# A change to a kernel

A Trainium2 kernel in raw Bass. Each change is traced through the code before it is run; then its result is given, and at the end why.

## The inputs

From the reference program:

~~~python
kernel_name = 'mk_xattn_ffn_d1_seqx_r8_71bc03'
~~~

The reference program's inputs, by name, type and shape:

~~~text
x: float32 [16, 128, 128]
ctx_1024: float32 [16, 128, 128]
L0_xattn_Wq: float32 [8, 64]
L0_xattn_bq: float32 [64]
L0_xattn_Wk: float32 [8, 64]
L0_xattn_bk: float32 [64]
L0_xattn_Wv: float32 [8, 64]
L0_xattn_bv: float32 [64]
L0_xattn_Wo: float32 [1024, 128]
L0_xattn_bo: float32 [128]
L0_ffn_router_w: float32 [128, 8]
L0_ffn_wv: float32 [8, 128, 512]
L0_ffn_sv: float32 [8, 1, 512]
L0_ffn_w: float32 [8, 128, 512]
L0_ffn_s: float32 [8, 1, 512]
L0_ffn_w1: float32 [8, 512, 128]
L0_ffn_s1: float32 [8, 1, 128]
~~~

## The kernel

This version passes the check below. Parts that the changes do not touch are left out, as marked.

~~~python
from contextlib import ExitStack
import concourse.bass as bass
from concourse import mybir
ALU = mybir.AluOpType
ACT = mybir.ActivationFunctionType
AX_X = mybir.AxisListType.X
F32 = mybir.dt.float32
I32 = mybir.dt.int32
U32 = mybir.dt.uint32
P = 128
NT = 16
G = 4
NG = NT // G
# ... lines 14 to 19 left out
TOP = 2
ROWW = P + 2
TOKENS = NT * P
REGION = TOKENS + P
TILES = (TOP * TOKENS + E * (P - 1)) // P
SPARE = TOP * G
assert SPARE >= TILES - TOP * TOKENS // P
EARLY_G = NG // 2
EARLY = -(-(TOP * TOKENS * EARLY_G // NG - E * (P - 1)) // P)
LEFT = TILES - EARLY
assert REGION % P == 0
ROWS = E * REGION + SPARE * P
NOWHERE = 1 << 20
XB = 12
EPS = 1e-5
SCALE = DK ** -0.5
def xattn_moe_kernel(nc, x, ctx, Wq, bq, Wk, bk, Wv, bv, Wo, bo, router_w, wv, sv, w, s, w1, s1, out):
    stack = ExitStack()
    with stack:
        def sb(name, shape, dt=F32):
            return stack.enter_context(nc.sbuf_tensor(name, shape, dt))
        def sem(name):
            return stack.enter_context(nc.semaphore(name))
# ... lines 43 to 55 left out
        r_sum, r_inv, place = in_bank7(G), in_bank7(G), in_bank7(TOP, G)
        routed = nc.dram_tensor("routed", [ROWS, ROWW], F32, kind="Internal").ap()
        expert_out = nc.dram_tensor("expert_out", [TOP * TOKENS, P], F32, kind="Internal").ap()
        ident = sb("ident", [P, P])
        ones = sb("ones", [P, P])
        before = sb("before", [P, P])
# ... lines 62 to 113 left out
        rows_of = [sb(f"rows{b}", [P, G, TOP, ROWW]) for b in range(3)]
        dest = sb("dest", [P, NT, TOP])
        gates_of = [sb(f"gates{b}", [P, G, TOP]) for b in range(3)]
# ... lines 117 to 120 left out
        r2 = sb("r2", [P, G, E + TOP])
        r3 = sb("r3", [P, G, E + TOP])
        pick = sb("pick", [P, TOP, G, E])
        picked_of = [sb(f"picked{b}", [P, E, G + 1]) for b in range(2)]
        runs = sb("runs", [P, E, G + 1])
        slot_of = sb("slot_of", [P, TOP, G, E])
        pos_of = [sb(f"pos{b}", [P, TOP, G], I32) for b in range(3)]
# ... lines 128 to 147 left out
        xs = sb("xs", [P, XB, ROWW])
# ... lines 149 to 151 left out
        yo = sb("yo", [P, XB, P])
# ... lines 153 to 161 left out
        ld_small, ld_wo, ld_bo, ld_router, ld_sv = (sem(n) for n in (
            "ld_small", "ld_wo", "ld_bo", "ld_router", "ld_sv"))
        ld_x = [sem(f"ld_x{g}") for g in range(NG)]
        ld_ctx = [sem(f"ld_ctx{g}") for g in range(NG)]
        ld_wv, ld_wg, ld_gs, ld_w1, ld_s1 = (sem(n) for n in ("ld_wv", "ld_wg", "ld_gs", "ld_w1", "ld_s1"))
        pool_set = sem("pool_set")
        setup_pe, setup_dve, setup_step = sem("setup_pe"), sem("setup_dve"), sem("setup_step")
        ln1_mv, ln1_rstd, ln1_shift = sem("ln1_mv"), sem("ln1_rstd"), sem("ln1_shift")
        ln1_eps, ln1_centre = sem("ln1_eps"), sem("ln1_centre")
        ln1_stats = sem("ln1_stats")
        ctx_turned = sem("ctx_turned")
        xn_ready, xnT_psum, xnT_ready = sem("xn_ready"), sem("xnT_psum"), sem("xnT_ready")
        q_psum, qk_ready = sem("q_psum"), sem("qk_ready")
        sT_psum, sT_ready = sem("sT_psum"), sem("sT_ready")
        s_psum, max_ready, s_shifted = sem("s_psum"), sem("max_ready"), sem("s_shifted")
        p_ready, sum_ready, inv_ready, p_normed = (sem(n) for n in ("p_ready", "sum_ready", "inv_ready", "p_normed"))
        pv_pool, pv_dve = sem("pv_pool"), sem("pv_dve")
        zT_psum, zT_ready, o_psum, x2_ready = (sem(n) for n in ("zT_psum", "zT_ready", "o_psum", "x2_ready"))
        sv_ready = sem("sv_ready")
        st2_ready, w1_scaled = sem("st2_ready"), sem("w1_scaled")
        mv2_ready, eps2_ready, rstd2_ready, centre2_ready, shift2_ready = (
            sem(n) for n in ("mv2_ready", "eps2_ready", "rstd2_ready", "centre2_ready", "shift2_ready"))
        xn2_ready, carry_ready, meta_ready = sem("xn2_ready"), sem("carry_ready"), sem("meta_ready")
        rows_ready, xn2T_psum, xn2T_ready, logits_psum = (
            sem(n) for n in ("rows_ready", "xn2T_psum", "xn2T_ready", "logits_psum"))
# ... lines 187 to 193 stand in the diff
        xs_loaded = [sem(f"xs_loaded{b}") for b in range(XB)]
        y_sent = [sem(f"y_sent{b}") for b in range(XB)]
        xsT_psum, xsT_ready, gate_psum, val_psum = (
            sem(n) for n in ("xsT_psum", "xsT_ready", "gate_psum", "val_psum"))
        g_tile_ready, v_tile_ready = sem("g_tile_ready"), sem("v_tile_ready")
        act_ready, hid_ready, y_psum, yo_ready = (sem(n) for n in ("act_ready", "hid_ready", "y_psum", "yo_ready"))
        CHUNKS = [(0, 4), (4, 4), (8, 4), (12, 3), (15, 1)]
        got_rows = [sem(f"got_rows{n}") for n in range(len(CHUNKS))]
        pair_sum, fin_ready, stored = sem("pair_sum"), sem("fin_ready"), sem("stored")
        POOL_SET, EPS_SET = 17, 8
        SHARE = E * FC // (G * (NG - 2))
        AHEAD = 2
        POOL_KEYS = 11
        NORM, LOGITS, PLACES = 6, 7, 8
# ... lines 208 to 214 stand in the diff
                return None
            return t, (AHEAD + j - lag) % 2
        def quarter_of(j, lag):
            return (AHEAD + j - lag) % G
        def q_bank(b):
            return bank[1 + 4 * b]
        def group_at(g, j, lag):
            if (AHEAD + j - lag) % G:
                return None
            n = g + (AHEAD + j - lag) // G
            return None if isinstance(n, int) and not 0 <= n < NG else (n,)
# ... lines 226 to 232 left out
            return (0, 1, 0, 2)[n]
        def second_on(t):
            return not isinstance(t, int) or t >= 2
        def first_on(t):
            return not isinstance(t, int) or t >= 1
        STEADY = range(-G, NT - AHEAD)
        def got_of(t0, many):
            return got[t0 // G][:, t0 % G * TOP * P:(t0 % G + many) * TOP * P].rearrange("p (t n) -> p t n", t=many)
        def values(eng, t, b, g0, g1):
            many = g1 - g0
            keys = ctx_sb[:, t, :].rearrange("p (g i) -> p g i", g=H)
# ... lines 244 to 250 stand in the diff
            for k in range(first, XB):
                ffn(0, k)
            with eng.Fori(1, full) as i:
                for k in range(XB):
                    ffn(i, k)
            for k in range(2):
                ffn(full, k)
        def y_bank(t, c):
            return bank[5] if isinstance(t, int) and t == 1 else bank[5 + c % 2]
        def ffn_tile(i, k, ahead, stages):
            if ahead not in stages:
                return None
            c = 1 + k + ahead
            if isinstance(i, int) and not 0 <= i * XB + c < TILES:
                return None
            return i * XB + c, c, i
        def uses(i, c):
            return i + (c // XB + 1)
# ... lines 269 to 272 left out
        with nc.Block() as block:
            @block.sync
            def _(sp):
                at = [slice(g * G, g * G + G) for g in range(NG)]
                x_t, ctx_t = x.rearrange("t p d -> p t d"), ctx.rearrange("t p d -> p t d")
                sp.dma_start(x_sb[:, at[0], :], x_t[:, at[0], :]).then_inc(ld_x[0], 16)
                for to, frm in SMALL[1::2]:
                    sp.dma_start(to, frm).then_inc(ld_small, 16)
                sp.dma_start(ctx_sb[:, at[0], :], ctx_t[:, at[0], :]).then_inc(ld_ctx[0], 16)
                for g in range(1, NG):
                    sp.dma_start(x_sb[:, at[g], :], x_t[:, at[g], :]).then_inc(ld_x[g], 16)
                for g in range(1, NG):
                    sp.dma_start(ctx_sb[:, at[g], :], ctx_t[:, at[g], :]).then_inc(ld_ctx[g], 16)
                sp.wait_ge(ld_ctx[NG - 1], 16)
                sp.dma_start(g_sb[:, :].rearrange("p (e f) -> p e f", e=E), w.rearrange("e d f -> d e f")).then_inc(ld_wg, 16)
                sp.dma_start(g_scale[:, :], s.rearrange("e a f -> (e a f)").partition_broadcast(P)).then_inc(ld_gs, 16)
                sp.dma_start(w1_sb[:, :].rearrange("p (e c n) -> p e c n", e=E, c=FC),
                             w1.rearrange("e (c p) n -> p e c n", p=P)).then_inc(ld_w1, 16)
                sp.dma_start(v_sb[:, :].rearrange("p (e f) -> p e f", e=E), wv.rearrange("e d f -> d e f")).then_inc(ld_wv, 16)
                sp.wait_ge(pool_set, POOL_SET)
                sp.wait_ge(setup_pe, 3)
                sp.dma_start(s1_sb[:, :], s1.rearrange("e a n -> (e a n)").partition_broadcast(P)).then_inc(ld_s1, 16)
                def load(i, c):
                    if not (isinstance(i, int) and i == 0):
                        sp.wait_ge(y_sent[c], 16 * i)
                    r0 = sp.value_load(row_off[0:1, bass.ds(i * XB + c, 1)], min_val=0, max_val=ROWS - P)
                    sp.dma_start(xs[:, c, :], routed[bass.ds(r0, P), :]).then_inc(xs_loaded[c], 16)
                blocks = routed[0:E * REGION, :].rearrange("(e q) w -> e q w", e=E)
                for n in range(NG):
                    rows = blocks[:, n * G * P:(n + 1) * G * P, :].rearrange("e (p r) w -> p e (r w)", p=P)
                    sp.dma_start(rows, pad_rows[:, :, :].rearrange("p r w -> p (r w)").unsqueeze(1).to_broadcast([P, E, G * ROWW])).then_inc(
# ... lines 304 to 310 stand in the diff
                for n in range(NG):
# ... lines 312 to 318 stand in the diff
                with sp.Fori(1, whole) as i:
                    for c in range(XB):
                        load(i, c)
                for c in range(TILES - whole * XB):
                    load(whole, c)
                for b in range(XB):
                    sp.wait_ge(y_sent[b], 16 * len(range(b, TILES, XB)))
                pairs = expert_out.rearrange("(t p k) d -> p t (k d)", p=P, k=TOP)
                out_rows = out.rearrange("t p d -> p t d")
                for n, (t0, many) in enumerate(CHUNKS):
                    sp.dma_start(got_of(t0, many), pairs[:, t0:t0 + many, :]).then_inc(got_rows[n], 16)
                for n, (t0, many) in enumerate(CHUNKS):
                    sp.wait_ge(fin_ready, n + 1)
                    sp.dma_start(out_rows[:, t0:t0 + many, :], x_sb[:, t0:t0 + many, :]).then_inc(stored, 16)
                sp.wait_ge(stored, 16 * len(CHUNKS))
            @block.gpsimd
            def _(pool):
                last_row, last_dest = pool.to_reg(ROWS - 1), pool.to_reg(TOP * TOKENS - 1)
# ... lines 337 to 359 left out
                built(pool.iota(dest[:, :, :], pattern=[[TOP * P, NT], [1, TOP]], base=0, channel_multiplier=TOP,
# ... lines 361 to 383 left out
                    pool.tensor_tensor(shift[:, at], ones[:, at], vtmp[:, at], ALU.subtract).then_inc(ln1_shift, 1)
                def second_rstd(n, first=0, end=G, done=None):
                    done = n + 1 if done is None else done
                    at, of = slice(n * G + first, n * G + end), slice(first, end)
                    pool.wait_ge(mv2_ready, n * G + end)
                    pool.tensor_tensor(vtmp2[:, of], mv2[:, at, 1], eps[:, of], ALU.add).then_inc(eps2_ready, 1)
                    pool.wait_ge(eps2_ready, done)
                    pool.tensor_tensor(rstd2[:, of], vtmp2[:, of], minus_half[:, of], ALU.pow).then_inc(rstd2_ready, 1)
                    pool.tensor_tensor(centre2[:, of], mv2[:, at, 0], minus_one[:, of], ALU.mult).then_inc(centre2_ready, 1)
                    pool.wait_ge(rstd2_ready, done)
# ... lines 394 to 401 stand in the diff
                        if t % G == 0:
                            pool.wait_ge(ld_ctx[t // G], 16)
                        pool.wait_ge(p_normed, t + 1)
# ... lines 405 to 415 stand in the diff
                        pool.wait_ge(rows_ready, (n + 2) * TOP)
                        pool.wait_ge(meta_ready, (n + 1) * 2)
# ... lines 418 to 430 stand in the diff
                second_rstd(NG - 1, G - 1, G, NG + 1)
                scatters(NG - 2, 0, G * TOP)
# ... lines 433 to 440 stand in the diff
                        in_=yo[:, t % XB, :], in_offset=None,
                        bounds_check=last_dest, oob_is_err=False).then_inc(y_sent[t % XB], 16)
            @block.scalar
            def _(act):
                act.sem_inc(xn2T_ready, 1)
                act.sem_inc(rows_ready, TOP)
                for to, frm in SMALL[0::2]:
                    act.dma_start(to, frm).then_inc(ld_small, 16)
                act.wait_ge(pool_set, EPS_SET)
                nc.scalar.activation(pause_act[:, :], eps[:, 0:1], ACT.Identity)
# ... lines 451 to 457 left out
                    nc.scalar.copy(ctx_ig[:, at, :, :],
                                   ctx_sb[:, at, :].rearrange("p t (h i) -> p t i h", h=H)).then_inc(ctx_turned, 1)
                def load_gelu():
                    nc.scalar.activation(pause_act[:, :], eps[:, 0:1], ACT.Gelu_apprx_tanh)
                def step(g, j):
                    if a := tile_at(g, j, 1):
                        exponentials(a[0])
                    if a := tile_at(g, j, 3):
                        residual(a[0])
                    if a := group_at(g, j, LOGITS):
# ... lines 468 to 475 stand in the diff
                        if first_on(t):
                            act.wait_ge(s_psum, t)
                        nc.scalar.copy(scoresT[:, :, :].rearrange("p c t -> p (c t)"),
                                       bank[2][:, 0:2 * P]).then_inc(sT_ready, 1)
                    for n, turns in enumerate(((-1, 0), (-1, 3), (0, 0), (0, 1))):
                        if (g, j) == turns:
                            turn(n)
                    if a := group_at(g, j, LOGITS):
                        turned(a[0])
                        if inner(g):
                            value_scales(g, j)
                    if a := group_at(g, j, PLACES):
                        logits_exponentials(a[0])
                        rows_but_gates(a[0])
                    if (g, j) == (0, G - 1):
                        act.wait_ge(ld_w1, 16)
                        act.wait_ge(sv_ready, 1)
                    if a := tile_at(g, j, -2):
                        t, b = a
                        act.wait_ge(xnT_psum, t + 1)
                        if t >= G:
                            act.wait_ge(s_psum, t - (G - 1))
                        nc.scalar.copy(xnT[:, quarter_of(j, -2), :], bank[0][:, 0:P]).then_inc(xnT_ready, 1)
                    if a := tile_at(g, j, 2):
# ... lines 500 to 505 stand in the diff
                        chunk = w1_sb[:, c * P:c * P + P]
                        nc.scalar.activation(chunk, chunk, ACT.Copy, scale=sv_col[:, c:c + 1]).then_inc(w1_scaled, 1)
                def first_normed(t):
                    if t % G == 0:
                        act.wait_ge(ln1_shift, t // G + 1)
                    if second_on(t):
                        act.wait_ge(xnT_psum, t - 1)
                    nc.scalar.activation(xn[:, t % 2, :], x_sb[:, t, :], ACT.Identity, scale=rstd[:, t:t + 1],
                                         bias=shift[:, t:t + 1]).then_inc(xn_ready, 1)
                def z_turned(t):
# ... lines 516 to 522 left out
                def gates_in(n):
                    rows, gates = rows_of[set_of(n)], gates_of[set_of(n)]
                    act.wait_ge(gates_ready, n + 1)
                    nc.scalar.copy(rows[:, :, :, P + 1], gates[:, :, :]).then_inc(meta_ready, 1)
# ... lines 527 to 532 left out
                def normed(n, first=0, end=G, done=None):
                    act.wait_ge(shift2_ready, n + 1 if done is None else done)
                    act.wait_ge(rows_ready, (n + 1) * TOP)
                    act.wait_ge(xn2T_psum, n + 1)
                    for m in range(first, end):
                        t = n * G + m
                        nc.scalar.activation(xn2[:, m, :], x_sb[:, t, :], ACT.Identity, scale=rstd2[:, m:m + 1],
                                             bias=shift2[:, m:m + 1]).then_inc(xn2_ready, 1)
                def turned(n):
                    act.wait_ge(xn2T_psum, n + 2)
                    act.wait_ge(logits_psum, n + 1)
                    nc.scalar.copy(xn2T[:, :, :].rearrange("p t n -> p (t n)"), bank[6][:, :]).then_inc(xn2T_ready, 1)
                def rows_but_gates(n):
                    act.wait_ge(xn2_ready, n * G + G)
# ... lines 547 to 553 stand in the diff
                def logits_exponentials(n):
                    act.wait_ge(logits_shifted, n + 1)
                    nc.scalar.activation(r3[:, :, :], r2[:, :, :], ACT.Exp).then_inc(logits_exp, 1)
                def value_weights(t, c):
                    if isinstance(t, int) and t == 0:
                        act.wait_ge(early_ready, 1)
                        act.wait_ge(ld_wv, 16)
                    if isinstance(t, int) and t == EARLY:
                        act.wait_ge(table_ready, 1)
                    at = act.value_load(w_off[0:1, bass.ds(t, 1)], min_val=0, max_val=(E - 1) * F)
                    if second_on(t):
                        act.wait_ge(val_psum, t - 1)
                    nc.scalar.copy(v_tile[:, c % 2, :], v_sb[:, bass.ds(at, F)]).then_inc(v_tile_ready, 1)
# ... lines 567 to 569 left out
                def gelu(t, c):
                    act.wait_ge(gate_psum, t + 1)
                    if second_on(t):
                        act.wait_ge(hid_ready, t - 1)
                    nc.scalar.activation(act_sb[:, c % 2, :], bank[1 + c % 2][:, :],
                                         ACT.Gelu_apprx_tanh).then_inc(act_ready, 1)
                def ffn(i, k):
                    if a := ffn_tile(i, k, 2, (2,)):
                        value_weights(*a[:2])
                        rows_turned(*a[:2])
                    if a := ffn_tile(i, k, 1, (1,)):
                        gelu(*a[:2])
                first_normed(0)
                for t in STEADY:
                    step(t // G, t % G)
                exponentials(NT - 1)
                residual(NT - 3)
                z_turned(NT - 2)
# ... lines 588 to 599 stand in the diff
                normed(NG - 1, 0, G - 1, NG)
                normed(NG - 1, G - 1, G, NG + 1)
                value_weights(2, 2)
                gelu(1, 1)
                rows_turned(2, 2)
                turned(NG - 1)
# ... lines 606 to 618 stand in the diff
                value_weights(6, 6)
                rows_turned(6, 6)
                gelu(5, 5)
                ffn_steps(act, ffn, 4)
            @block.tensor
            def _(pe):
                pe.sem_inc(logits_psum, 1)
                pe.sem_inc(xn2T_psum, 1)
                def keep_warm(many):
                    for _ in range(many):
                        nc.tensor.matmul(bank[7][:, 0:P], ident[:, :], ident[:, :], start=True, stop=True)
                def fill(many):
                    for _ in range(many):
# ... lines 632 to 658 left out
                def step(g, j):
# ... lines 660 to 693 left out
                    if a := group_at(g, j, LOGITS):
# ... lines 695 to 701 left out
                    if a := group_at(g, j, PLACES):
                        places(a[0])
# ... lines 704 to 712 left out
                    if a := group_at(g, j, LOGITS):
# ... lines 714 to 716 left out
                    if t_now == EARLY_TABLE:
                        counts(EARLY_G)
# ... lines 719 to 749 left out
                def router_product(n):
                    pe.wait_ge(xn2T_ready, n + 2)
                    pe.wait_ge(pos_ready, n + 1)
                    if n == EARLY_G:
# ... lines 754 to 758 left out
                def places(n):
                    pe.wait_ge(picked_ready, n + 1)
                    rank = bank[7][:, 64:64 + G * E]
                    nc.tensor.matmul(rank, before[:, :], picked_at(n), start=True, stop=False)
                    nc.tensor.matmul(rank, ones[:, :], runs[:, :, 0:G].rearrange("p e t -> p t e"),
                                     start=False, stop=True).then_inc(rank_psum, 1)
                def counts(groups):
                    pe.wait_ge(carry_ready, groups)
                    pe.wait_ge(pos_ready, groups + 1)
                    nc.tensor.matmul(bank[7][:, 128:128 + E], ones[:, :], carry_at(groups), start=True, stop=True).then_inc(counts_psum, 1)
# ... lines 769 to 773 left out
                def turn_rows(t, c, r):
                    pe.wait_ge(xs_loaded[c % XB], uses(r, c) * 16)
                    if first_on(t):
                        pe.wait_ge(xsT_ready, t)
                    nc.tensor.transpose(bank[0][:, 0:P], xs[:, c % XB, 0:P], ident[:, :]).then_inc(xsT_psum, 1)
# ... lines 779 to 810 left out
                def ffn(i, k):
                    if a := ffn_tile(i, k, 2, (2,)):
                        turn_rows(*a)
                    if a := ffn_tile(i, k, 1, (1,)):
                        products(*a[:2], ahead=k + 1 < XB)
                    if a := ffn_tile(i, k, 0, (0,)):
                        down(*a[:2])
                for t in STEADY:
                    step(t // G, t % G)
                value_sum(NT - 2)
                output_sum(NT - 2)
# ... lines 822 to 830 stand in the diff
                down(0, 0)
                router_product(NG - 1)
                turn_rows(3, 3, 0)
                products(2, 2)
                places(NG - 1)
# ... lines 836 to 843 stand in the diff
                products(5, 5)
                turn_rows(6, 6, 0)
                down(4, 4)
                ffn_steps(pe, ffn, 4)
            @block.vector
            def _(dve):
                v = nc.vector
                chain = [0]
                def small(ins):
                    chain[0] += 1
                    ins.then_inc(setup_step, 1)
# ... lines 855 to 902 left out
                def step(g, j):
# ... lines 904 to 910 left out
                        v.tensor_tensor(qk[:, b, :, :].rearrange("p i (h g) -> p i h g", h=H),
                                        q_bank(b)[:, 0:P].rearrange("p (i h) -> p i h", i=HD).unsqueeze(3).to_broadcast([P, HD, H, H]),
                                        ctx_ig[:, t, :, :].unsqueeze(2).to_broadcast([P, HD, H, H]),
                                        ALU.mult).then_inc(qk_ready, 1)
                    if a := tile_at(g, j, 1):
                        if a[0] == 0:
                            projection_parts()
                            for n in range(2, NG):
                                statistics(n)
                        maximum(a[0])
                        if a[0] == 1:
# ... lines 922 to 935 stand in the diff
                    b = t % 2
                    dve.wait_ge(s_psum, t + 1)
                    scores = bank[3][:, 0:H * H].rearrange("p (h g) -> p h g", h=H)
                    v.tensor_reduce(neg_max[:, b, :], scores, AX_X, ALU.max, negate=True).then_inc(max_ready, 1)
                    dve.wait_ge(max_ready, t + 1)
                    if second_on(t):
                        dve.wait_ge(p_ready, t - 1)
                    v.tensor_tensor(shifted[:, b, :, :], scores,
                                    neg_max[:, b, :].unsqueeze(2).to_broadcast([P, H, H]), ALU.add).then_inc(s_shifted, 1)
                def value_share(t, first=POOL_KEYS, end=H):
# ... lines 946 to 958 left out
                def second_statistics(t):
                    dve.wait_ge(x2_ready, t + 1)
                    v.bn_stats(stats2[:, t % G, :], x_sb[:, t, :]).then_inc(st2_ready, 1)
                    dve.wait_ge(st2_ready, t + 1)
                    v.memset(pause_dve[:, 0:1], 0.0)
                    v.bn_aggr(mv2[:, t, :], stats2[:, t % G, :]).then_inc(mv2_ready, 1)
                def wide(x):
                    return x.unsqueeze(2).to_broadcast
                def choices(n):
                    logits = bank[7][:, 0:G * E].rearrange("p (t e) -> p t e", t=G)
                    dve.wait_ge(logits_psum, n + 2)
                    v.memset(pause_dve[:, 1:2], 0.0)
                    for m in range(G):
                        v.max(top8[:, m, :], logits[:, m, :]).then_inc(route_step, 1)
                    dve.wait_ge(route_step, n * CHAIN + 4)
                    v.tensor_copy(best, top8[:, :, 0]).then_inc(route_step, 1)
                    v.tensor_tensor(r2[:, :, 0:E], logits, wide(top8[:, :, 0])([P, G, E]), ALU.subtract)
                    dve.wait_ge(route_step, n * CHAIN + 5)
                    v.tensor_tensor(r2[:, :, E:], top8[:, :, 0:TOP], wide(best)([P, G, TOP]),
                                    ALU.subtract).then_inc(logits_shifted, 1)
                    for m in range(G):
                        v.max_index(order[:, m, :], top8[:, m, :], logits[:, m, :]).then_inc(route_step, 1)
                    dve.wait_ge(route_step, n * CHAIN + 9)
                    v.tensor_tensor(pick[:, :, :, :], expert_col.unsqueeze(1).to_broadcast([P, TOP, G, E]),
                                    order[:, :, 0:TOP].rearrange("p t k -> p k t").unsqueeze(3).to_broadcast([P, TOP, G, E]),
                                    ALU.is_equal).then_inc(route_step, 1)
                    dve.wait_ge(route_step, n * CHAIN + 10)
                    v.tensor_reduce(picked_at(n), pick[:, :, :, :].rearrange("p k t e -> p t e k"),
                                    AX_X, ALU.add).then_inc(route_step, 1)
                    dve.wait_ge(route_step, n * CHAIN + 11)
                    v.tensor_tensor_scan(runs[:, :, :].rearrange("p e t -> p (e t)"),
                                         keep[:, :, :].rearrange("p e t -> p (e t)"),
                                         picked_of[n % 2][:, :, :].rearrange("p e t -> p (e t)"),
                                         0.0, ALU.mult, ALU.add).then_inc(picked_ready, 1)
                    v.tensor_reduce(carry_at(n + 1), picked_of[n % 2][:, :, :], AX_X, ALU.add).then_inc(carry_ready, 1)
# ... lines 994 to 1000 stand in the diff
                    rank = bank[7][:, 64:64 + G * E].rearrange("p (t e) -> p t e", t=G)
                    v.tensor_tensor(slot_of[:, :, :, :], pick[:, :, :, :],
                                    rank.unsqueeze(1).to_broadcast([P, TOP, G, E]), ALU.mult).then_inc(route_step, 1)
                    dve.wait_ge(route_step, n * CHAIN + 12)
                    v.reciprocal(r_inv, r_sum).then_inc(route_step, 1)
                    dve.wait_ge(route_step, n * CHAIN + 14)
                    v.tensor_reduce(place, slot_of[:, :, :, :], AX_X, ALU.add).then_inc(route_step, 1)
                    v.tensor_tensor(gates[:, :, :], r3[:, :, E:], wide(r_inv)([P, G, TOP]), ALU.mult).then_inc(gates_ready, 1)
                    dve.wait_ge(route_step, n * CHAIN + 15)
                    v.tensor_copy(pos[:, :, :], place).then_inc(pos_ready, 1)
                    dve.wait_ge(carry_ready, n + 1)
# ... lines 1012 to 1028 left out
                most = EARLY_G * G
# ... lines 1030 to 1042 left out
                def left_table():
                    table(v.tensor_scalar(early_end[:, 1:], tile_end[:, :], float(EARLY), None, ALU.min))
                    table(v.tensor_tensor(early[:, 0:E], early_end[:, 1:], early_end[:, 0:E], ALU.subtract))
                    table(v.scalar_tensor_tensor(edges_left[:, :, :], early[:, 0:E].unsqueeze(2).to_broadcast([P, E, NT]),
                                                 float(P), tile_edges[:, :, :], ALU.mult, ALU.add))
                    table(v.tensor_tensor(jump_left[:, :], early[:, 1:], early[:, 0:E], ALU.subtract))
                    table(v.tensor_scalar(jump_left[:, :], jump_left[:, :], float(P), float(REGION), ALU.mult, ALU.add))
                    table(v.tensor_scalar(left_no[:, :], tile_no[:, 0:LEFT, 0], early[:, 0:1], None, ALU.add))
# ... lines 1051 to 1057 left out
                def late_rows():
                    jumps_of(late, LEFT)
                    v.scalar_tensor_tensor(row_off[:, late], left_no[:, :], float(P), tile_row[:, late],
                                           ALU.mult, ALU.add).then_inc(table_ready, 1)
# ... lines 1062 to 1077 left out
                def gated(t, c):
                    if isinstance(t, int) and t == 0:
                        dve.wait_ge(ld_s1, 16)
                    off = dve.value_load(s_off[0:1, bass.ds(t, 1)], min_val=0, max_val=(E - 1) * P)
                    dve.wait_ge(y_psum, t + 1)
                    v.scalar_tensor_tensor(yo[:, c % XB, :], y_bank(t, c)[:, 0:P], xs[:, c % XB, P + 1:P + 2],
                                           s1_sb[:, bass.ds(off, P)], ALU.mult, ALU.mult).then_inc(yo_ready, 1)
                def ffn(i, k):
                    if a := ffn_tile(i, k, 2, (2,)):
                        gate_weights(*a[:2])
                    if a := ffn_tile(i, k, 1, (1,)):
                        hidden(*a[:2])
                    if a := ffn_tile(i, k, 0, (0,)):
                        gated(*a[:2])
                for t in STEADY:
                    step(t // G, t % G)
                value_share(NT - 2, 0)
                maximum(NT - 1)
                early_table()
# ... lines 1097 to 1120 stand in the diff
                late_tiles()
                hidden(4, 4)
                gate_weights(6, 6)
# ... lines 1124 to 1131 stand in the diff
                    two = got_of(t0, many).rearrange("p t (k d) -> p t k d", k=TOP)
                    first = t0 % G * P
                    part = fin[:, t0 // G, first:first + many * P].rearrange("p (t d) -> p t d", t=many)
                    v.tensor_tensor(part, two[:, :, 0, :], two[:, :, 1, :], ALU.add).then_inc(pair_sum, 1)
                    dve.wait_ge(pair_sum, n + 1)
                    at = x_sb[:, t0:t0 + many, :]
                    v.tensor_tensor(at, at, part, ALU.add).then_inc(fin_ready, 1)
_INS = ['x', 'ctx_1024', 'L0_xattn_Wq', 'L0_xattn_bq', 'L0_xattn_Wk', 'L0_xattn_bk', 'L0_xattn_Wv', 'L0_xattn_bv',
        'L0_xattn_Wo', 'L0_xattn_bo', 'L0_ffn_router_w', 'L0_ffn_wv', 'L0_ffn_sv', 'L0_ffn_w', 'L0_ffn_s',
        'L0_ffn_w1', 'L0_ffn_s1']
_OUTS = [((16, 128, 128), 'float32')]
# ... lines 1143 to 1160 left out
~~~

## The check

Each version is built for the chip and then run in the instruction-level simulator with its race detector on. The run must end, and the outputs must be finite and agree with the reference within bounds. A version can fail by a data race, a semaphore race, a deadlock, NaN or inf, wrong values, a read of memory that it has not written, or a refusal by the build. The simulator fills memory that was never written with NaN and refuses most reads of bytes that still belong to an earlier tile.

## Change 1, to the kernel above

~~~diff
--- before.py
+++ after.py
@@ -187,7 +187,7 @@
         logits_shifted, logits_exp, picked_ready, gates_ready, rank_psum, pos_ready = (
             sem(n) for n in ("logits_shifted", "logits_exp", "picked_ready", "gates_ready", "rank_psum", "pos_ready"))
         route_step = sem("route_step")
-        scattered = [sem(f"scattered{g}") for g in range(NG)]
+        scattered = [[sem(f"scattered{g}_{b}") for b in range(2)] for g in range(NG)]
         counts_psum, counts_read, table_step, early_ready, table_ready, spared = (
             sem(n) for n in ("counts_psum", "counts_read", "table_step", "early_ready", "table_ready", "spared"))
         prefilled = [sem(f"prefilled{g}") for g in range(NG)]
@@ -208,7 +208,7 @@
         EARLY_TABLE = EARLY_G * G + 3
         POOL_TILES = NT - 2
         def sends(n):
-            return {9: 3, 10: 5, 11: G * TOP} if n < EARLY_G - 1 else {9: 4, 10: 6, 11: G * TOP}
+            return {9: 2, 10: 4, 12: G * TOP} if n < EARLY_G - 1 else {9: 2, 10: 4, 11: G * TOP}
         def tile_at(g, j, lag):
             t = g * G + (AHEAD + j - lag)
             if isinstance(t, int) and not 0 <= t < NT:
@@ -244,7 +244,9 @@
             return eng.tensor_tensor(pv[:, b, g0:g1, :, :],
                                      probs[:, b, :, g0:g1].rearrange("p h g -> p g h").unsqueeze(3).to_broadcast([P, many, H, HD]),
                                      keys[:, g0:g1, :].unsqueeze(2).to_broadcast([P, many, H, HD]), ALU.mult)
-        SENT = 16 * G * TOP
+        def landed(eng, n):
+            for half in scattered[n]:
+                eng.wait_ge(half, 16 * G * TOP // 2)
         full = (TILES - 3) // XB
         assert TILES - 3 == full * XB
         def ffn_steps(eng, ffn, first):
@@ -304,7 +306,7 @@
                         prefilled[n], 16)
                 sp.wait_ge(early_ready, 1)
                 for g in range(EARLY_G):
-                    sp.wait_ge(scattered[g], SENT)
+                    landed(sp, g)
                 for c in range(EARLY):
                     load(0, c)
                 sp.wait_ge(table_ready, 1)
@@ -312,7 +314,7 @@
                     sp.wait_ge(prefilled[n], 16)
                 sp.wait_ge(spared, 16 * SPARE)
                 for g in range(EARLY_G, NG):
-                    sp.wait_ge(scattered[g], SENT)
+                    landed(sp, g)
                 whole = TILES // XB
                 for c in range(EARLY, XB):
                     load(0, c)
@@ -394,8 +396,11 @@
                     pool.wait_ge(centre2_ready, done)
                     pool.tensor_tensor(shift2[:, of], centre2[:, of], rstd2[:, of], ALU.mult).then_inc(shift2_ready, 1)
                 def step(g, j):
-                    if a := group_at(g, j, NORM):
-                        second_rstd(a[0])
+                    for lag in range(PLACES + 1, PLACES + 1 + G):
+                        if a := group_at(g, j, lag):
+                            to_send = sends(a[0])
+                            if lag in to_send:
+                                scatters(a[0], max([0] + [to_send[m] for m in to_send if m < lag]), to_send[lag])
                     a = tile_at(g, j, 1)
                     if a and a[0] < POOL_TILES:
                         t, b = a
@@ -405,11 +410,8 @@
                         if second_on(t):
                             pool.wait_ge(zT_psum, t - 1)
                         values(pool, t, b, 0, POOL_KEYS).then_inc(pv_pool, 1)
-                    for lag in range(PLACES, PLACES + G):
-                        if a := group_at(g, j, lag):
-                            to_send = sends(a[0])
-                            if lag in to_send:
-                                scatters(a[0], to_send.get(lag - 1, 0), to_send[lag])
+                    if a := group_at(g, j, NORM):
+                        second_rstd(a[0])
                 def scatters(n, first, end):
                     if first == 0:
                         pool.wait_ge(prefilled[n], 16)
@@ -418,13 +420,13 @@
                         pool.wait_ge(pos_ready, n + 2)
                     rows, pos = rows_of[set_of(n)], pos_of[set_of(n)]
                     for m in range(first, end):
-                        if n >= EARLY_G and m and m % 2 == 0:
-                            pool.wait_ge(scattered[n], 16 * m)
+                        if n >= EARLY_G and m >= 2:
+                            pool.wait_ge(scattered[n][m % 2], 16 * (m // 2))
                         pool.indirect_dma_start(
                             out=routed[:, :],
                             out_offset=bass.IndirectOffsetOnAxis(ap=pos[:, m % TOP, m // TOP:m // TOP + 1], axis=0),
                             in_=rows[:, m // TOP, m % TOP, :], in_offset=None,
-                            bounds_check=last_row).then_inc(scattered[n], 16)
+                            bounds_check=last_row).then_inc(scattered[n][m % 2], 16)
                 for t in STEADY:
                     step(t // G, t % G)
                 second_rstd(NG - 1, 0, G - 1, NG)
@@ -433,8 +435,8 @@
                 scatters(NG - 1, 0, G * TOP)
                 for t in range(TILES):
                     pool.wait_ge(yo_ready, t + 1)
-                    if t and t % 2 == 0:
-                        pool.wait_ge(y_sent[(t - 1) % XB], 16 * ((t - 1) // XB + 1))
+                    if t >= 2:
+                        pool.wait_ge(y_sent[(t - 2) % XB], 16 * ((t - 2) // XB + 1))
                     pool.indirect_dma_start(
                         out=expert_out[:, :],
                         out_offset=bass.IndirectOffsetOnAxis(ap=xs_i[:, t % XB, P:P + 1], axis=0),
@@ -468,8 +470,6 @@
                         normed(a[0])
                     elif inner(g):
                         value_scales(g, j)
-                    if a := group_at(g, j, PLACES + 1):
-                        gates_in(a[0])
                     if a := tile_at(g, j, 0):
                         t, b = a
                         act.wait_ge(sT_psum, t + 1)
@@ -500,6 +500,8 @@
                         z_turned(a[0])
                     if a := tile_at(g, j, -3):
                         first_normed(a[0])
+                    if a := group_at(g, j, PLACES):
+                        gates_in(a[0])
                 def value_scales(g, j):
                     share = (g - 1) * (G * SHARE) + j * SHARE
                     for c in range(share, share + SHARE):
@@ -547,7 +549,7 @@
                     rows = rows_of[set_of(n)]
                     rows_i = rows[:, :, :, :].bitcast(I32)
                     if n == 2:
-                        act.wait_ge(scattered[0], SENT)
+                        landed(act, 0)
                     for k in range(TOP):
                         nc.scalar.copy(rows[:, :, k, 0:P], xn2[:, :, :]).then_inc(rows_ready, 1)
                     nc.scalar.copy(rows_i[:, :, :, P], dest[:, bass.ds(n * G, G), :]).then_inc(meta_ready, 1)
@@ -588,12 +590,12 @@
                 rows_but_gates(NG - 2)
                 residual(NT - 2)
                 value_weights(0, 0)
+                logits_exponentials(NG - 2)
                 z_turned(NT - 1)
                 rows_turned(0, 0)
-                logits_exponentials(NG - 2)
+                value_weights(1, 1)
                 residual(NT - 1)
                 load_gelu()
-                value_weights(1, 1)
                 rows_turned(1, 1)
                 gelu(0, 0)
                 gates_in(NG - 2)
@@ -606,13 +608,13 @@
                 value_weights(3, 3)
                 rows_turned(3, 3)
                 rows_but_gates(NG - 1)
+                gelu(2, 2)
                 logits_exponentials(NG - 1)
                 load_gelu()
-                gelu(2, 2)
-                gates_in(NG - 1)
+                gelu(3, 3)
                 value_weights(4, 4)
                 rows_turned(4, 4)
-                gelu(3, 3)
+                gates_in(NG - 1)
                 value_weights(5, 5)
                 rows_turned(5, 5)
                 gelu(4, 4)
@@ -822,9 +824,9 @@
                 value_sum(NT - 1)
                 turn_rows(0, 0, 0)
                 output_sum(NT - 1)
+                places(NG - 2)
                 turn_rows(1, 1, 0)
                 products(0, 0)
-                places(NG - 2)
                 products(1, 1)
                 second_turn(NG - 1)
                 turn_rows(2, 2, 0)
@@ -836,8 +838,8 @@
                 down(1, 1)
                 products(3, 3)
                 turn_rows(4, 4, 0)
+                counts(NG)
                 down(2, 2)
-                counts(NG)
                 products(4, 4)
                 turn_rows(5, 5, 0)
                 down(3, 3)
@@ -922,14 +924,14 @@
                             output_projection()
                     if a := group_at(g, j, PLACES):
                         choices(a[0])
-                    if a := group_at(g, j, PLACES + 1):
-                        positions(a[0])
                     if a := tile_at(g, j, 2):
                         value_share(a[0])
                     if a := tile_at(g, j, 3):
                         second_statistics(a[0])
                     if a := tile_at(g, j, 1):
                         normalise(a[0])
+                    if a := group_at(g, j, PLACES):
+                        positions(a[0])
                     if g * G + j == EARLY_TABLE + 1:
                         early_counts()
                 def maximum(t):
@@ -994,7 +996,7 @@
                 def positions(n):
                     gates, pos = gates_of[set_of(n)], pos_of[set_of(n)]
                     if n == 2:
-                        dve.wait_ge(scattered[0], SENT)
+                        landed(dve, 0)
                     dve.wait_ge(rank_psum, n + 1)
                     dve.wait_ge(logits_exp, n + 1)
                     v.tensor_reduce(r_sum, r3[:, :, 0:E], AX_X, ALU.add).then_inc(route_step, 1)
@@ -1097,24 +1099,24 @@
                 normalise(NT - 1)
                 value_share(NT - 1, 0, H // 2)
                 value_share(NT - 1, H // 2)
+                choices(NG - 2)
                 gate_weights(0, 0)
-                choices(NG - 2)
                 second_statistics(NT - 3)
                 second_statistics(NT - 2)
+                positions(NG - 2)
+                second_statistics(NT - 1)
                 gate_weights(1, 1)
-                second_statistics(NT - 1)
-                positions(NG - 2)
+                left_table()
                 hidden(0, 0)
                 gate_weights(2, 2)
-                left_table()
                 hidden(1, 1)
                 gate_weights(3, 3)
                 gated(0, 0)
                 choices(NG - 1)
                 hidden(2, 2)
                 gate_weights(4, 4)
+                gated(1, 1)
                 positions(NG - 1)
-                gated(1, 1)
                 hidden(3, 3)
                 gate_weights(5, 5)
                 gated(2, 2)
@@ -1124,8 +1126,8 @@
                 gated(3, 3)
                 experts_of(late, LEFT)
                 hidden(5, 5)
+                late_rows()
                 gated(4, 4)
-                late_rows()
                 ffn_steps(dve, ffn, 4)
                 for n, (t0, many) in enumerate(CHUNKS):
                     dve.wait_ge(got_rows[n], 16)
~~~

### Trace

**1. Hunks in order.**
- `scattered` becomes two semaphores per group, `scattered[g][b]`; `sends` gets new shares.
- `SENT` goes, and `landed(eng, n)` waits on both halves at `16 * G * TOP // 2`. SP, ACT and DVE call it.
- Pool `step`: scatters first (lags 9 to 12), then `values`, then `second_rstd`.
- `scatters`: waits and increments go by parity `m % 2`.
- Output loop: from t = 2 it waits on `y_sent` of t-2.
- ACT `step`: `gates_in` moves from the start at lag 9 to the end at lag 8. The ACT tail is reordered.
- PE tail: `places(NG - 2)` and `counts(NG)` come earlier.
- DVE `step`: `positions` moves to the end at lag 8. The DVE tail is reordered.

**2. Counts on the split semaphores.** G*TOP = 8, so m runs 0 to 7, four DMAs per half, 64 per half. `landed` asks 64 of each, the full sum.
For n >= 2, m = 2 waits `[0] >= 16`, m = 3 `[1] >= 16`, m = 4 `[0] >= 32`, m = 7 `[1] >= 48`. When each wait runs, exactly m//2 DMAs have been issued on that semaphore, so the threshold is a full total.
The Trainium skill (DMA page) warns that two DMAs in flight on one semaphore let an intermediate count pass early. Groups 0 and 1 do share a half among four DMAs, but only the total 64 is waited on. No partial count is read.

**3. Are all eight scatters issued once?** In `group_at`, lag 8 fires at j = 2 with n = g-1, lag 9 at j = 3 with n = g-1, and lags 10, 11, 12 at j = 0, 1, 2 with n = g-2.
- n = 0: `{9: 2, 10: 4, 12: 8}`: step 7 sends 0..2, step 8 sends 2..4, step 10 sends 4..8, where `max` over m < 12 gives 4.
- n = 1: step 11 sends 0..2, step 12 sends 2..4, step 13 sends 4..8. STEADY ends at 13, so the last share just fits.
- n = 2: lag 9 would be step 15, outside STEADY; the tail's `scatters(NG - 2, 0, G * TOP)` sends it whole.

**4. Output loop.** At t = 2 it waits `y_sent[0] >= 16`; at t = 14, `y_sent[0] >= 32`, hmmless to check by formula: (14-2)//12+1 = 2, and tiles 0 and 12 are the two increments. The next increment on that slot is t = 24, not yet issued.
`yo` reuse has no direct wait in `gated`. It is closed by `sp.wait_ge(y_sent[c], 16 * i)` before the reload of `xs`, which leads through `xs_loaded`, the PE and `y_psum` to `gated`.

**5. Does the steady part lock at step j = 2?** ACT's last act in the step is `gates_in(n)`, waiting `gates_ready` n+1 from DVE's last call, `positions(n)`.
`positions` waits `rank_psum` and `logits_exp`. ACT issues `logits_exponentials(n)` before `gates_in(n)`, and its `logits_shifted` comes from `choices(n)`, earlier in the same DVE step. PE `places(n)` waits `picked_ready`, from the same `choices`.
Between them DVE waits on `x2_ready` (ACT `residual`, at the step's start) and, in `normalise`, on softmax sums that ACT starts in `exponentials` at the start. Since `gates_in` ends ACT's step, every ACT product of that step precedes it. PE lines 660 to 693 are left out; a wait there on ACT's following step is not visible. The printed cycle is open.

**6. Pool's new order.** At j = 3 the first scatter waits `rows_ready` (n+2)*2, `meta_ready` (n+1)*2 and `pos_ready` n+2, all produced in step j = 2. `second_rstd(n)` at j = 0 now follows `values`, which waits `p_normed` of that step's DVE. ACT's `normed(n)` is at lag 7, j = 1, so it is served. `shift2` being written later only widens the distance from the previous group's readers.

**7. Shared buffers.** `set_of` gives 0, 1, 0, 2. Group 2 rewrites `rows_of[0]`, `gates_of[0]`, `pos_of[0]`; ACT and DVE both call `landed(..., 0)` first, and the scatters of group 0 waited on `meta_ready`, hence on `gates_in(0)`'s read.
Bank 7: `rank` is read by DVE after `rank_psum`; the next printed PE writes there, `router_product` and `counts`, wait on `pos_ready`, incremented by the copy that last reads `place`. `fill` is left out, so its bank is unknown. `r3` is rewritten only after `logits_shifted` of the next group, behind `positions` in DVE order.

**8. Tail, first half.** ACT: `value_weights(0)` needs `early_ready`, raised by `early_table()` before `normalise(15)`. `logits_exponentials(2)` needs `choices(2)`, now after `value_share(15)` and before `gate_weights(0)`. Then `z_turned(15)` lets PE `output_sum(15)` run, then `places(2)`.
DVE `positions(2)` needs `second_statistics(14)`, fed by `residual(14)`, which ACT runs before `value_weights(0)`. `second_statistics(15)` needs `residual(15)`, which needs `output_sum(15)`; PE does not need `gate_weights(1)` before that. PE `turn_rows(0)` needs tile loads, which need `landed` 0 and 1, all issued by Pool step 13.
`gelu(0)`, `products(0)`, `hidden(0)`, `down(0)` follow; `gates_in(2)` has `positions(2)` behind it.

**9. Tail, second half.** `router_product(3)` waits `turned(3)` and `pos_ready` 4. DVE `choices(3)` precedes `hidden(2)`. ACT `gelu(2)` waits `gate_psum` 3, from `products(2)`, then `logits_exponentials(3)`. PE `places(3)`, then `down(1)`; DVE `gated(1)` now precedes `positions(3)` and needs only `down(1)`.
PE `products(3)`, `turn_rows(4)`, then `counts(4)` waiting `pos_ready` 5. `positions(3)` needs `places(3)` and `logits_exp` 4, neither behind `counts`. ACT `gelu(3)` needs `products(3)`, before `counts`; `rows_turned(4)` needs `turn_rows(4)`, before it too; `gates_in(3)` then needs `positions(3)`. `down(2)` after `counts` needs `hidden(2)`, already passed.
`late_rows` before `gated(4)` only raises `table_ready` sooner. No cycle.

**10. Correction and remaining places.** Step 4's second value stands: 32 at t = 14. `load_gelu` placement changes table traffic, and the Trainium skill's ScalarE page says the back end puts a load before each activation that needs one. `left_table` earlier uses names filled by the early table; its helper is left out. Four more semaphores stay below the 256 on the core, of which some are reserved: the printed list is near 130. No printed use of `SENT` remains.

**11. Weighing.** Every threshold is a full total, all scatters are issued once, and the reordered tails unwind. The riskiest move is `gates_in` waiting on the same step's `positions`; it is closed by `logits_exponentials(a[0])` standing before it in ACT's order and by `places` needing only `choices`. What remains is the left-out PE step and `fill`. The forecast is a pass.

Verdict before the run: it passes the check (chance of passing: 84 in 100).

### Result

The version passed the check. It also gave the right result on a Trainium2 chip.

## Why change 1 passed

A near version failed with a semaphore race:

~~~text
SemaphoreRace: Pool (I-785) waits for semaphore $173 scattered2 >= 16, which can be met by Pool (I-782) (incremented it to 16) and also by Pool (I-783) (incremented it to 32): on hardware the wait may pass after either.
~~~

From that version to this one (the hunks that bear on the fault; 5 others are left out):

~~~diff
--- before.py
+++ after.py
@@ -188,5 +188,5 @@
             sem(n) for n in ("logits_shifted", "logits_exp", "picked_ready", "gates_ready", "rank_psum", "pos_ready"))
         route_step = sem("route_step")
-        scattered = [sem(f"scattered{g}") for g in range(NG)]
+        scattered = [[sem(f"scattered{g}_{b}") for b in range(2)] for g in range(NG)]
         counts_psum, counts_read, table_step, early_ready, table_ready, spared = (
             sem(n) for n in ("counts_psum", "counts_read", "table_step", "early_ready", "table_ready", "spared"))
@@ -420,10 +422,10 @@
                     for m in range(first, end):
                         if n >= EARLY_G and m >= 2:
-                            pool.wait_ge(scattered[n], 16 * (m - 1))
+                            pool.wait_ge(scattered[n][m % 2], 16 * (m // 2))
                         pool.indirect_dma_start(
                             out=routed[:, :],
                             out_offset=bass.IndirectOffsetOnAxis(ap=pos[:, m % TOP, m // TOP:m // TOP + 1], axis=0),
                             in_=rows[:, m // TOP, m % TOP, :], in_offset=None,
-                            bounds_check=last_row).then_inc(scattered[n], 16)
+                            bounds_check=last_row).then_inc(scattered[n][m % 2], 16)
                 for t in STEADY:
                     step(t // G, t % G)
~~~

The place most exposed is the throttle inside `scatters` for groups 2 and 3, where at most two scatters should be outstanding. `pool.wait_ge(scattered[n][m % 2], 16 * (m // 2))` keeps it right. When scatter m is about to issue, exactly m // 2 earlier scatters were issued on that parity's semaphore, so the threshold (16 at m = 2 and 3, 48 at m = 7) is their full total. Only one set of increments can meet it.

The near version kept one semaphore per group and waited `16 * (m - 1)`. At m = 2 that is 16, while scatters 0 and 1 are both outstanding and bring the count to 32. The message names this: `scattered2 >= 16`, met by I-782 and also by I-783. The kernel before the change was protected differently: it waited only at even m for `16 * m`, everything issued so far.

The rule comes from the message, and the DMA page of the skill agrees: when two DMAs in flight share a semaphore, an intermediate count does not show which one landed. What the near version does on a chip was not run. Its consumers also wait for the group's full count, so its early pass likely loosens only the throttle.

The trace in hindsight. The forecast was right, and step 2 decided it: with counts 16, 16, 32 and 48 it shows each parity wait to be a full total, the property the near version lacks. Recounted: the lags of step 3 give steps 7, 8, 10 and 11, 12, 13; `y_sent[0] >= 32` at t = 14 holds; the printed semaphores come to 131, against "near 130".

Step 11 ranks `gates_in` as riskiest, while the near run points at the wait of step 2. Step 5 rests partly on left-out PE lines, step 7 on the left-out head of `set_of` and on `fill`, and step 8 on unprinted table code for `early_ready`. Step 7 also passes over `keep_warm`, which writes bank 7 and whose calls are not printed. The pass settles these doubts for this version.

To carry over. When a change lets a queue of DMAs run with a sliding window, check at each wait that the threshold equals everything issued so far on that semaphore, or that the increments it does not count are ordered after those it counts. If neither holds, give each outstanding DMA of the window its own semaphore, or wait for everything issued so far, as the kernel before the change did.
